# A change to a kernel

A Trainium2 kernel in raw Bass. Each change is traced through the code before it is run; then its result is given, and at the end why.

## The inputs

From the reference program:

~~~python
kernel_name = 'mk_decoder_preln_d2_seqx_r4_e1f229'
~~~

The reference program's inputs, by name, type and shape:

~~~text
x: float32 [8, 512, 256]
ctx_1024: float32 [8, 64, 256]
mask_Bx1xSxS2_bk1: bool [8, 1, 512, 64]
L0_attn_w_q: float32 [256, 1024]
L0_attn_w_k: float32 [256, 1024]
L0_attn_w_v: float32 [256, 1024]
L0_attn_w_proj: float32 [1024, 256]
L0_attn_b_proj: float32 [256]
L0_attn_ln_gamma: float32 [256]
L0_attn_ln_beta: float32 [256]
L0_xattn_Wq: float32 [256, 256]
L0_xattn_bq: float32 [256]
L0_xattn_Wk: float32 [256, 256]
L0_xattn_bk: float32 [256]
L0_xattn_Wv: float32 [256, 256]
L0_xattn_bv: float32 [256]
L0_ffn_W1: float32 [8, 1024, 256]
L0_ffn_b1: float32 [8, 1024]
L0_ffn_W2: float32 [8, 256, 1024]
L0_ffn_b2: float32 [8, 256]
L1_attn_gate_norm_w: float32 [256]
L1_attn_gate_in_norm_w: float32 [256]
L1_attn_gate_w: float32 [8, 256]
L1_attn_gp_norm_w: float32 [8, 256]
L1_attn_gp_w: float32 [8, 1024, 256]
L1_attn_dp_norm_w: float32 [8, 512]
L1_attn_dp_w: float32 [8, 256, 512]
L1_xattn_Wq: float32 [256, 256]
L1_xattn_bq: float32 [256]
L1_xattn_Wk: float32 [256, 256]
L1_xattn_bk: float32 [256]
L1_xattn_Wv: float32 [256, 256]
L1_xattn_bv: float32 [256]
L1_xattn_Wo: float32 [256, 256]
L1_xattn_bo: float32 [256]
L1_ffn_w1: float32 [1024, 256]
L1_ffn_b1: float32 [1024]
L1_ffn_w2: float32 [256, 1024]
L1_ffn_b2: float32 [256]
~~~

## The kernel

This version passes the check below. Parts that the changes do not touch are left out, as marked.

~~~python
from contextlib import ExitStack
import numpy as np
import concourse.bass as bass
from concourse import mybir
F32 = mybir.dt.float32
F16 = mybir.dt.float16
BF16 = mybir.dt.bfloat16
I32 = mybir.dt.int32
U32 = mybir.dt.uint32
U8 = mybir.dt.uint8
ALU = mybir.AluOpType
ACT = mybir.ActivationFunctionType
AX = mybir.AxisListType
# ... lines 14 to 16 left out
P = 128
B, S, D = 8, 512, 256
TT = S // P
NT = B * TT
DC = D // P
SK = 64
ROUND = 1.5 * 2.0 ** 23
RSQRT_SEED = float(0x5F3759DF)
# ... lines 25 to 27 left out
        self.X = self.sb("X", [P, NT + TT, D], F32)
        self.ident = self.sb("ident", [P, P], F32)
        self.ident16 = self.sb("ident16", [P, P], BF16)
        self.ones_row = self.sb("ones_row", [1, P], F32)
        self.row_stats, self.mean_var = self.sb("row_stats", [P, NT, 6], F32), self.sb("mean_var", [P, NT, 2], F32)
        self.ps = ctx.enter_context(nc.psum_tensor("ps", [P, 8, 512], F32))
    def sb(self, name, shape, dt, ctx=None):
        return (ctx or self.ctx).enter_context(self.nc.sbuf_tensor(name, shape, dt))
    def sem(self, name, ctx=None):
        return (ctx or self.ctx).enter_context(self.nc.semaphore(name))
# ... lines 38 to 42 left out
    def __init__(self, core, ctx, tag, eps, tiles=TT):
        self.core, self.eps = core, eps
# ... lines 45 to 47 left out
        self.half = core.sb(f"{tag}_half", [P, tiles], F32, ctx)
        self.rstd = core.sb(f"{tag}_rstd", [P, tiles], F32, ctx)
        self.tmp = core.sb(f"{tag}_tmp", [P, tiles], F32, ctx)
# ... lines 51 to 67 left out
def rsqrt(nc, dve, out, value, half, tmp, steps=range(3)):
    if 0 in steps:
        nc.vector.tensor_scalar(tmp.bitcast(I32), value.bitcast(I32), 1, None, ALU.arith_shift_right)
        nc.vector.tensor_scalar(half, value, -0.5, None, ALU.mult)
        dve.drain()
        nc.vector.tensor_scalar(out.bitcast(I32), tmp.bitcast(I32), -1.0, RSQRT_SEED, ALU.mult, ALU.add)
        dve.drain()
    for _ in steps:
        nc.vector.tensor_tensor(tmp, out, out, ALU.mult)
        dve.drain()
        nc.vector.tensor_tensor(tmp, tmp, half, ALU.mult)
        dve.drain()
        nc.vector.scalar_tensor_tensor(out=out, in0=tmp, scalar=1.5, in1=out, op0=ALU.add, op1=ALU.mult)
        dve.drain()
# ... lines 82 to 91 left out
        self.core, self.n = core, n
        self.most = core.sb(f"{tag}_most", [n, 1], F32, ctx)
        self.row = core.sb(f"{tag}_row", [n, P], F32, ctx)
        self.all, self.columns = core.ps[:, back, 0:n], core.ps[0:n, there, 0:P]
        self.ready, self.turned, self.spread, self.done = (
            core.sem(f"{tag}_{what}", ctx) for what in ("ready", "turned", "spread", "done"))
    def turn(self, pe, column):
        nc, ident = self.core.nc, self.core.ident
# ... lines 100 to 103 left out
        nc, ident = self.core.nc, self.core.ident
# ... lines 105 to 123 left out
        made = core.sem("constants_made")
# ... lines 125 to 141 left out
def self_attention(core, x, w_q, w_k, w_v, w_proj, b_proj, gamma, beta):
    nc, X, ps, ident = core.nc, core.X, core.ps, core.ident
# ... lines 144 to 152 left out
    with ExitStack() as ctx:
        sb = lambda name, shape, dt=F32: core.sb(f"a_{name}", shape, dt, ctx)
        sem = lambda name: core.sem(f"a_{name}", ctx)
        lasting = lambda name: core.sem(f"a_{name}")
        wq, wk, wv = (sb(n, [P, 2, DC, HH], F16) for n in ("wq", "wk", "wv"))
        wp = sb("wp", [P, HC, D])
        bias, gam, bet = (sb(n, [P, D]) for n in ("bias", "gam", "bet"))
        peak, peak_all = sb("peak", [P, 3]), sb("peak_all", [P, 3])
        power, up, down = sb("power", [P, 3], I32), sb("up", [P, 3], I32), sb("down", [P, 3], I32)
# ... lines 162 to 207 left out
        ROW, ST, AV, JOB = 0, 2, 5, 6
# ... lines 209 to 271 left out
                def turn_rows(c, bank):
                    take(bank)
                    for t in range(TT):
                        last = nc.tensor.transpose(ps[:, JOB + bank, t * P:(t + 1) * P], xn[:, t, c * P:(c + 1) * P], ident[:])
                    last.then_inc(job_act, 1)
# ... lines 277 to 308 left out
                def rows(c, pair):
                    s = c % 2
                    if pair == 0:
                        pe.wait_ge(qd_loaded[s], 16 * 2)
                        pe.sem_inc(qd_loaded[s], -(16 * 2))
                    pe.wait_ge(row_taken, 1)
                    pe.sem_inc(row_taken, -1)
                    for j in (2 * pair, 2 * pair + 1):
                        last = nc.tensor.matmul(ps[:, ROW + j % 2, :], qd[:, s, j, :], qk[:, s, K_HI, :], start=True, stop=True)
                    last.then_inc(row_full, 1)
# ... lines 319 to 815 left out
        self.core, self.bank = core, bank
# ... lines 817 to 822 left out
    def rows(self, dve, b):
        ln, X = self.ln, self.core.X
        ln.statistics(dve, lambda t: X[:, b * TT + t, :])
        ln.inverse_root(dve)
        self.normalise(dve, b)
# ... lines 828 to 842 left out
        nc, ps, bank = self.core.nc, self.core.ps, self.bank if bank is None else bank
# ... lines 844 to 855 left out
class GateRows:
    E, K = 8, 2
    SEQUENCES = (3, B - 3)
    TILES = tuple(TT * n for n in SEQUENCES)
    ROOM_T = max(TILES)
    def __init__(self, core, routes, ctx):
        self.core, self.slot, self.share = core, routes.slot, routes.share
        sb = lambda name, shape, dt=F32: core.sb(f"gate_{name}", shape, dt, ctx)
        sem = lambda name: core.sem(f"gate_{name}", ctx)
        E, K, T = self.E, self.K, self.ROOM_T
        self.ROOM = min(int(512 * 1.5), NT * P // E)
        self.ROWS = E * self.ROOM
        assert K == routes.K and self.ROWS == routes.ROWS
        self.outbox = routes.outbox
        self.inbox = core.nc.dram_tensor("expert_in", (self.ROWS, D), F32, kind="Internal").ap()
        self.u = sb("u", [P, NT, D])
        self.logits = sb("logits", [P, NT, E])
        self.probs, self.hot, self.before = (sb(n, [P, T, E]) for n in ("probs", "hot", "before"))
# ... lines 874 to 881 left out
        self.made, self.less_top, self.powers = sem("made"), sem("less_top"), sem("powers")
# ... lines 883 to 887 left out
        first = sum(self.TILES[:h])
# ... lines 889 to 951 left out
        nc, ps, N = self.core.nc, self.core.ps, self.TILES[h] * self.E
# ... lines 953 to 956 left out
        nc, ps, E, n = self.core.nc, self.core.ps, self.E, self.TILES[h]
        N = n * E
        place, before, hot, sums = (x[:, 0:n] for x in (self.place, self.before, self.hot, self.sums))
# ... lines 960 to 970 left out
        last = nc.vector.tensor_tensor(place, before, upto_count, ALU.add)
# ... lines 972 to 994 left out
        tiles = self.tiles(h)
# ... lines 996 to 1000 left out
def middle(core, gate, context, w_q, b_q, w_k, b_k, w_v, b_v, w_1, b_1, w_2, b_2, gate_norm, gate_in_norm, gate_w):
    nc, X, ps, ident, ident16 = core.nc, core.X, core.ps, core.ident, core.ident16
# ... lines 1003 to 1005 left out
    FC = F // P
    BANKS, EARLY = 8, 6
    E = gate.E
# ... lines 1009 to 1011 left out
    CHOICE = [sum(gate.SEQUENCES[:h + 1]) - 1 + GATES for h in range(EARLY_PARTS)]
    ps16 = lambda i: ps[:, i, :].bitcast(BF16)
    with ExitStack() as ctx:
        sb = lambda name, shape, dt=F32: core.sb(f"c_{name}", shape, dt, ctx)
        sbf = lambda name, shape, dt=F32: core.sb(f"f_{name}", shape, dt, ctx)
        sem = lambda name: core.sem(f"c_{name}", ctx)
        lasting = lambda name: core.sem(f"c_{name}")
# ... lines 1019 to 1022 left out
        peak, step, per_step = (sb(n, [P, 3]) for n in ("peak", "step", "per_step"))
# ... lines 1024 to 1041 left out
        bias = sbf("bias", [P, 2, DC])
# ... lines 1043 to 1045 left out
        square, root_half, root_tmp, root = (sbg(n, [P, 4, TT]) for n in ("square", "root_half", "root_tmp", "root"))
# ... lines 1047 to 1059 left out
        up, minus_up = sbg("up", [P, 1]), sbg("minus_up", [P, 1])
# ... lines 1061 to 1063 left out
        v_ready, squared, per_made, u_made, zeros_made = (semg(n) for n in ("v_ready", "squared", "per_made", "u_made", "zeros_made"))
        r_made, r_turned, r_out, gates_full = (semg(n) for n in ("r_made", "r_turned", "r_out", "gates_full"))
# ... lines 1066 to 1112 left out
        with nc.Block() as block:
# ... lines 1114 to 1169 left out
                def turn_rows(src, bank, done):
                    for t in range(TT):
                        last = nc.tensor.transpose(ps[:, bank, t * P:(t + 1) * P], src(t), ident[:])
                    last.then_inc(done, 1)
                def rows(b, c, bank):
                    if c == 0:
                        pe.wait_ge(rows_made, 1)
                        pe.sem_inc(rows_made, -1)
                    take(bank)
                    turn_rows(lambda t: xn[:, t, c * P:(c + 1) * P], bank, rows_turned)
# ... lines 1180 to 1430 left out
                def rows_turned_out(c, bank):
                    act.wait_ge(rows_turned, 1)
                    act.sem_inc(rows_turned, -1)
                    nc.scalar.activation(xnT[:, c, :], ps[:, bank, :], ACT.Copy).then_inc(free[bank], 1)
                    act.drain().then_inc(rows_out, 1)
# ... lines 1436 to 1586 left out
            def _(dve):
# ... lines 1588 to 1590 left out
                def less_maximum(bank):
                    dve.wait_ge(sc_full, 1)
                    dve.sem_inc(sc_full, -1)
                    rows = ps[:, bank, 0:TT * SK].rearrange("p (t k) -> p t k", k=SK)
# ... lines 1595 to 1599 left out
                def seed(value, half, tmp, root):
# ... lines 1601 to 1718 left out
                dve.drain().then_inc(over.ready, 1)
                dve.wait_ge(gate_loaded, 16 * 3)
                nc.vector.tensor_reduce(gw_sum[0:E, :], gw[:], AX.X, ALU.add, apply_absolute_value=True).then_inc(gw_part, 1)
# ... lines 1722 to 1793 left out
class Routes:
    def __init__(self, core, ctx):
        self.core = core
        self.K = 2
        self.ROWS = NT * P
        self.outbox = core.nc.dram_tensor("expert_out", (self.ROWS + 1, D), F32, kind="Internal").ap()
# ... lines 1800 to 1806 left out
    def choose(self, pool, b, first=False):
# ... lines 1808 to 1819 left out
    def add(self, dve, b, choices=range(2)):
# ... lines 1821 to 1832 left out
def experts(core, routes, gate, up_norm, up_w, down_norm, down_w):
    nc, X, ps, ident, ident16 = core.nc, core.X, core.ps, core.ident, core.ident16
    E, I, K = 8, 512, 2
    ROOM = min(int(I * 1.5), NT * P // E)
    ROWS = E * ROOM
    assert ROOM == gate.ROOM
    inbox, outbox = gate.inbox, gate.outbox
    RT = ROOM // P
    assert RT == TT
    O = 2 * I
    OC, IC = O // P, I // P
    ps16 = lambda i: ps[:, i, :].bitcast(BF16)
    with ExitStack() as outer:
        upT = core.sb("m_upT", [P, E, DC, O], BF16, outer)
        downT = core.sb("m_downT", [P, E, IC, D], BF16, outer)
        w_mean = core.sb("m_w_mean", [P, E, 2], F32, outer)
# ... lines 1849 to 1852 left out
        def load(sp, e, j):
            sp.dma_start(x_in[:, j], inbox[e * ROOM:(e + 1) * ROOM, :].rearrange("(t p) d -> p t d", p=P)).then_inc(x_loaded[j], 16)
        with ExitStack() as ctx:
            sb = lambda name, shape, dt=F32: core.sb(f"g_{name}", shape, dt, ctx)
            sem = lambda name: core.sem(f"g_{name}", ctx)
            lasting = lambda name: core.sem(f"g_{name}")
            junk = sb("junk", [P, OC * D], BF16)
            BUFFERS = 3
            W_UP, W_ALL = OC * D, OC * D + DC * I
            stage = [sb(f"stage{j}", [P, W_ALL]) for j in range(BUFFERS)]
            up = [w[:, 0:W_UP].rearrange("p (c h) -> p c h", h=D) for w in stage]
# ... lines 1864 to 1871 left out
            with nc.Block() as block:
                @block.sync
                def _(sp):
                    for e in range(E):
# ... lines 1876 to 1879 left out
                        sp.dma_start(up[j], up_w[e].rearrange("(c p) h -> p c h", p=P)).then_inc(w_loaded[j], 16)
# ... lines 1881 to 1888 left out
                def _(pool):
# ... lines 1890 to 1893 left out
                def _(act):
                    gate.power(act, REST)
                    def magnitudes(e):
# ... lines 1897 to 1899 left out
                        for i, w in enumerate((up[j], down[j])):
                            flat = w.rearrange("p c n -> p (c n)")
                            nc.scalar.activation(junk[:, 0:flat.shape[1]], flat, ACT.Abs, accum_out=w_sum[:, j, i:i + 1])
                            act.drain()
                        act.drain().then_inc(w_part, 1)
                    def turned_out(e):
                        for i in range(3):
# ... lines 1907 to 1909 left out
                            nc.scalar.activation(dst, ps16(TURNED + i), ACT.Copy).then_inc(w_out, 1)
# ... lines 1911 to 1917 left out
                def _(pe):
# ... lines 1919 to 1922 left out
                    def turn(e):
# ... lines 1924 to 1928 left out
                        for m in range(DC):
                            for c in range(OC):
                                last = nc.tensor.transpose(ps16(TURNED + m)[:, c * P:(c + 1) * P],
                                                           w3[:, c * D + m * P:c * D + (m + 1) * P], ident16[:])
                            last.then_inc(w_turned, 1)
                        for c in range(IC):
                            for m in range(DC):
                                at = OC * D + m * I + c * P
                                last = nc.tensor.transpose(ps16(TURNED + DC)[:, c * D + m * P:c * D + (m + 1) * P], w3[:, at:at + P], ident16[:])
# ... lines 1938 to 1951 left out
                def _(dve):
# ... lines 1953 to 1956 left out
                    for e in range(E):
# ... lines 1958 to 1960 left out
                        mean = w_mean[:, e, :]
                        for i, n in enumerate((O * D, D * I)):
# ... lines 1963 to 1967 left out
                        parts = ((0, up[j], slice(0, W_UP)), (1, down[j], slice(W_UP, W_ALL)))
                        flat = lambda w: w.rearrange("p c n -> p (c n)")
                        for i, w, part in parts:
                            nc.vector.tensor_scalar(below[:, part], flat(w), minus_half_w[:, i:i + 1], None, ALU.is_lt)
                        dve.drain()
                        if e:
                            dve.wait_ge(w3_used, 1)
                            dve.sem_inc(w3_used, -1)
                        for i, w, part in parts:
                            nc.vector.scalar_tensor_tensor(out=w3[:, part], in0=flat(w), scalar=half_w[:, i:i + 1], in1=below[:, part],
                                                           op0=ALU.is_gt, op1=ALU.subtract)
                        dve.drain().then_inc(w_round, 1)
                        dve.drain().then_inc(w_used, 1)
                    dve.wait_ge(w3_used, 1)
                    dve.sem_inc(w3_used, -1)
        with ExitStack() as ctx:
# ... lines 1984 to 2029 stand in the diff
                def _(pool):
                    def weigh_rows(e):
                        pool.wait_ge(x_loaded[e % 2], 16)
                        pool.sem_inc(x_loaded[e % 2], -16)
# ... lines 2034 to 2157 stand in the diff
                        pe.sem_inc(r2_out, -2)
                        for t in range(RT):
                            for c in range(IC):
                                last = nc.tensor.matmul(ps[:, R2T + t // 2, (t % 2) * D:(t % 2 + 1) * D], r2T[:, t, c, :], downT[:, e, c, :],
# ... lines 2162 to 2195 stand in the diff
                        dve.drain()
                        nc.vector.tensor_scalar(peak[:], peak[:], 1e-5, None, ALU.max)
                        dve.drain()
                        nc.vector.reciprocal(per_row[:, j], peak[:])
# ... lines 2200 to 2261 stand in the diff
    HD = D // H
    HPC = P // HD
    KEYS = B * SK
    CT = KEYS // P
    PC = H * SK // P
    with ExitStack() as ctx:
        sb = lambda name, shape, dt=F32: core.sb(f"x_{name}", shape, dt, ctx)
        sem = lambda name: core.sem(f"x_{name}", ctx)
        lasting = lambda name: core.sem(f"x_{name}")
        ahead = LookAhead(core, ctx, "x", 7)
# ... lines 2272 to 2288 left out
        kv_loaded, loaded, made = lasting("kv_loaded"), lasting("loaded"), sem("made")
# ... lines 2290 to 2298 left out
        SC, PT, AV, OT, OUT, MISC = 0, 2, 4, 5, 6, 7
        CHUNK = (MISC, OUT)
        KV_LOADS, LOADS = 1 + 2 + DC + 1, 2 + DC + 2
        with nc.Block() as block:
            @block.sync
            def _(sp):
                def load_w(i, done):
                    sp.dma_start(w[:, i], (w_q, w_k, w_v, w_o)[i].rearrange("(c p) n -> p c n", p=P)).then_inc(done, 16)
                def load_column(dst, src, done):
                    for c in range(DC):
                        sp.dma_start(dst[:, c:c + 1], src[c * P:(c + 1) * P].unsqueeze(1)).then_inc(done, 16)
# ... lines 2310 to 2319 left out
                next_weights.load(sp)
# ... lines 2321 to 2323 left out
            def _(pool):
# ... lines 2325 to 2334 left out
                pool.drain().then_inc(made, 2)
                for b in range(2):
                    routes.choose(pool, b, first=(b == 0))
                    routes.fetch(pool, range(2))
                def add_bias(b):
                    pool.wait_ge(rows_kept, 1)
                    pool.sem_inc(rows_kept, -1)
                    seq = X[:, bass.ds(b * TT, TT), :]
# ... lines 2343 to 2367 left out
            def _(pe):
# ... lines 2369 to 2484 left out
            def _(act):
                act.wait_ge(kv_loaded, 16 * KV_LOADS)
                for c in range(DC):
                    act.wait_ge(pre_full, 1)
                    act.sem_inc(pre_full, -1)
                    nc.scalar.activation(cT[:, c, :], ps[:, c, :], ACT.Copy).then_inc(pre_out, 1)
                for m in range(DC):
                    act.wait_ge(pre_full, 1)
                    act.sem_inc(pre_full, -1)
                    nc.scalar.activation(kT[:, m, :], ps[:, m, :], ACT.Identity, bias=bk_col[:, m:m + 1]).then_inc(pre_out, 1)
                def queries_out(m):
                    act.wait_ge(q_full, 1)
                    act.sem_inc(q_full, -1)
                    nc.scalar.activation(qT[:, m, :], ps[:, CHUNK[m], :], ACT.Identity, bias=bq_col[:, m:m + 1]).then_inc(q_out, 1)
# ... lines 2499 to 2503 left out
                def outputs_out():
                    act.wait_ge(oT_full, 1)
                    act.sem_inc(oT_full, -1)
                    nc.scalar.activation(oT[:].rearrange("p c q -> p (c q)"), ps[:, OT, 0:D], ACT.Copy).then_inc(oT_out, 1)
                def normalise(b):
                    act.wait_ge(root_made, 1)
                    act.sem_inc(root_made, -1)
                    for t in range(TT):
                        nc.scalar.activation(ahead.xn[:, t, :], X[:, b * TT + t, :], ACT.Identity,
                                             scale=ahead.ln.rstd[:, t:t + 1], bias=shift[:, t:t + 1])
# ... lines 2514 to 2516 left out
                def sequence(b, more, first=False):
                    for t in range(TT):
                        act.wait_ge(pT_full, 1)
                        act.sem_inc(pT_full, -1)
                        nc.scalar.activation(pT[:].rearrange("p c q -> p (c q)"),
                                             ps[:, PT:PT + 2, :].rearrange("p b n -> p (b n)"), ACT.Copy).then_inc(pT_out, 1)
# ... lines 2523 to 2535 left out
                act.wait_ge(made, 1)
                act.sem_inc(made, -1)
# ... lines 2538 to 2556 left out
            def _(dve):
# ... lines 2558 to 2579 left out
                def root(steps):
# ... lines 2581 to 2656 left out
class PairWeights:
    F = 1024
    FC = F // P
# ... lines 2660 to 2664 left out
        self.core = core
# ... lines 2666 to 2670 left out
        self.up, self.minus_up = core.sb("q_up", [P, 1], F32, ctx), core.sb("q_minus_up", [P, 1], F32, ctx)
        self.per_made = core.sem("q_per_made", ctx)
        self.parts = ((self.w1, self.unit1, self.per1, self.w1_8, self.FC), (self.w2, self.unit2, self.per2, self.w2_8, DC))
    def load(self, sp):
        w_1, b_1, w_2, b_2 = self.src
        sp.dma_start(self.w1[:], w_1.rearrange("(c p) h -> p c h", p=P)).then_inc(self.loaded, 16)
        sp.dma_start(self.w2[:], w_2.rearrange("(c p) o -> p c o", p=P)).then_inc(self.loaded, 16)
        sp.dma_start(self.b1_rows[:], b_1.rearrange("(c p) -> c p", p=P)).then_inc(self.loaded, 16)
        sp.dma_start(self.b2_rows[:], b_2.rearrange("(c p) -> c p", p=P)).then_inc(self.loaded, 16)
        sp.wait_ge(self.loaded, 16 * self.LOADS)
# ... lines 2681 to 2693 left out
    def whole(self, act, i):
        nc = self.core.nc
        w, unit, per, w8, n = self.parts[i]
        act.wait_ge(self.per_made, 1)
        act.sem_inc(self.per_made, -1)
        for c in range(n):
            nc.scalar.activation(w[:, c, :], w[:, c, :], ACT.Identity, scale=per[:, c:c + 1], bias=self.up[:])
        act.drain()
        nc.scalar.activation(w8[:].rearrange("p c n -> p (c n)"), w[:].rearrange("p c n -> p (c n)"), ACT.Identity,
                             bias=self.minus_up[:])
        act.drain()
def quantised_pair(core, weights, result):
    nc, X, ps, ident, ident16 = core.nc, core.X, core.ps, core.ident, core.ident16
    F, FC = weights.F, weights.FC
    EPS = weights.EPS
    ps16 = lambda i: ps[:, i, :].bitcast(BF16)
    b1_rows, b2_rows = weights.b1_rows, weights.b2_rows
    w1_8, w2_8, up, minus_up = weights.w1_8, weights.w2_8, weights.up, weights.minus_up
    unit1, per1, unit2, per2 = weights.unit1, weights.per1, weights.unit2, weights.per2
    loaded, LOADS = weights.loaded, weights.LOADS
    with ExitStack() as ctx:
        sb = lambda name, shape, dt=F32: core.sb(f"q_{name}", shape, dt, ctx)
        sem = lambda name: core.sem(f"q_{name}", ctx)
        mean_var = core.mean_var
        value, half, newton, rstd, row_shift = (sb(n, [P, NT]) for n in ("value", "half", "newton", "rstd", "row_shift"))
# ... lines 2719 to 2724 left out
        h_peaks, h_peak = sb("h_peaks", [P, B, FC]), sb("h_peak", [P, FC])
        h_most, h_unit, h_per = sb("h_most", [P, 1]), sb("h_unit", [P, 1]), sb("h_per", [P, 1])
        hb, scale, shift = sb("hb", [P, FC]), sb("scale", [P, FC]), sb("shift", [P, FC])
# ... lines 2728 to 2742 left out
        ROWS, TURN, OUT, BACK = 4, 2, 4, 6
# ... lines 2744 to 2755 left out
                def turn_rows(b):
                    j = b % 2
                    pe.wait_ge(rows_dve, 1)
                    pe.sem_inc(rows_dve, -1)
                    pe.wait_ge(rows_act, 1)
                    pe.sem_inc(rows_act, -1)
                    for c in range(DC):
                        pe.wait_ge(turned_out, 1)
                        pe.sem_inc(turned_out, -1)
                        for t in range(TT):
                            last = nc.tensor.transpose(ps[:, ROWS + 2 * j + c, t * P:(t + 1) * P], xn[:, j, t, c * P:(c + 1) * P], ident[:])
                        last.then_inc(turned, 1)
                    if b + 2 < B:
                        pe.drain().then_inc(rows_used_dve, 1)
# ... lines 2770 to 2783 left out
                def hidden(b, c, bank):
                    for m in range(DC):
                        last = nc.tensor.matmul(ps[:, bank, :], w1T[:, m, c * P:(c + 1) * P], x8[:, m, b * S:(b + 1) * S],
                                                start=(m == 0), stop=(m == DC - 1))
                    return last
# ... lines 2789 to 2920 left out
                def hidden_out(c):
                    act.wait_ge(h_full, 1)
                    act.sem_inc(h_full, -1)
                    nc.scalar.activation(z[:, c % 4, :], ps[:, c % 4, :], ACT.Relu, scale=scale[:, c:c + 1],
                                         bias=shift[:, c:c + 1]).then_inc(z_made, 1)
# ... lines 2926 to 3024 left out
                def round_hidden(b, c):
                    dve.wait_ge(z_made, 1)
                    dve.sem_inc(z_made, -1)
                    nc.vector.tensor_scalar(h8[:, b % 2, c, :], z[:, c % 4, :], ROUND, -ROUND, ALU.add, ALU.add).then_inc(z_used, 1)
                    if c == FC - 1:
                        dve.drain().then_inc(h8_made, 1)
# ... lines 3031 to 3055 left out
        core = Core(nc, ctx)
# ... lines 3057 to 3077 left out
    for name, value in inputs.items():
# ... lines 3079 to 3085 left out
~~~

## The check

Each version is built for the chip and then run in the instruction-level simulator with its race detector on. The run must end, and the outputs must be finite and agree with the reference within bounds. A version can fail by a data race, a semaphore race, a deadlock, NaN or inf, wrong values, a read of memory that it has not written, or a refusal by the build. The simulator fills memory that was never written with NaN and refuses most reads of bytes that still belong to an earlier tile.

## Change 1, to the kernel above

~~~diff
--- before.py
+++ after.py
@@ -1984,46 +1984,52 @@
             sb = lambda name, shape, dt=F32: core.sb(f"e_{name}", shape, dt, ctx)
             sem = lambda name: core.sem(f"e_{name}", ctx)
             lasting = lambda name: core.sem(f"e_{name}")
+            ABOVE = 1536.0
+            ps_f16 = lambda i: ps[:, i, :].bitcast(F16)
+            ident_f16, above, minus_above = sb("ident_f16", [P, P], F16), sb("above", [P, 1]), sb("minus_above", [P, 1])
             down_n = sb("down_n", [P, E, I])
             junk = sb("junk", [P, 2 * I], BF16)
-            value, half, tmp, rstd, peak, per_step = (sb(n, [P, RT]) for n in ("value", "half", "tmp", "rstd", "peak", "per_step"))
-            h_peak = sb("h_peak", [P, RT])
-            h_squares, step, h_step = sb("h_squares", [P, RT]), sb("step", [P, 2, RT]), sb("h_step", [P, 2, RT])
-            minus_round = sb("minus_round", [P, 1])
-            per_row = sb("per_row", [P, 2, RT])
-            a, r, rT = sb("a", [P, 2, RT, D]), sb("r", [P, RT, D], BF16), sb("rT", [P, RT, DC, P], BF16)
+            value, seed, tmp = (sb(n, [P, RT]) for n in ("value", "seed", "tmp"))
+            half = sb("half", [P, 2, RT])
+            peak, per_row, step = sb("peak", [P, RT]), sb("per_row", [P, 2, RT]), sb("step", [P, 2, RT])
+            h_peak, h_squares, rstd, h_most = (sb(n, [P, 2, RT]) for n in ("h_peak", "h_squares", "rstd", "h_most"))
+            per_step, h_step = sb("per_step", [P, 2, RT]), sb("h_step", [P, 2, RT])
+            a, r, rT = sb("a", [P, 2, RT, D]), sb("r", [P, RT, D], F16), sb("rT", [P, 2, RT, DC, P], BF16)
             gated, h = sb("gated", [P, 2, I]), sb("h", [P, RT, I])
             weighed = gate.u[:, 0:4 * RT, :].rearrange("p (j t a) d -> p j t (a d)", j=2, a=2)
-            r2, r2T = sb("r2", [P, RT, I], BF16), sb("r2T", [P, RT, IC, P], BF16)
+            r2, r2T = sb("r2", [P, RT, I], F16), sb("r2T", [P, RT, IC, P], BF16)
             c_out = sb("c_out", [P, RT, D])
-            x_used = sem("x_used")
-            rows_weighed, per_made, h_ready = (sem(n) for n in ("rows_weighed", "per_made", "h_ready"))
-            h_squared, h_squared_all = sem("h_squared"), sem("h_squared_all")
-            a_round, h_round, made = sem("a_round"), sem("h_round"), sem("made")
-            r_made, r_turned, r_out = sem("r_made"), sem("r_turned"), sem("r_out")
-            g_full, y_full, gated_made, h_made = (sem(n) for n in ("g_full", "y_full", "gated_made", "h_made"))
-            r2_made, r2_turned, r2_out = sem("r2_made"), sem("r2_turned"), sem("r2_out")
+            made, ident_made, x_used = sem("made"), sem("ident_made"), sem("x_used")
+            rows_weighed, per_made, r_made, r_out = (sem(n) for n in ("rows_weighed", "per_made", "r_made", "r_out"))
+            g_full, y_full, gated_made = (sem(n) for n in ("g_full", "y_full", "gated_made"))
+            h_squared_all, seeded, h_most_made, h_step_made = (
+                sem(n) for n in ("h_squared_all", "seeded", "h_most_made", "h_step_made"))
+            per_step_made, r2_dve, r2_act = sem("per_step_made"), sem("r2_dve"), sem("r2_act")
+            r2_turned, r2_out = sem("r2_turned"), sem("r2_out")
             c_full, c_made, c_stored = (sem(n) for n in ("c_full", "c_made", "c_stored"))
+            h_made, r_turned = lasting("h_made"), lasting("r_turned")
             R2T, RIN, G = 0, 3, 4
+            ACT_TILES = (2, 3)
+            DVE_TILES = (0, 1)
             with nc.Block() as block:
                 @block.sync
                 def _(sp):
+                    def load_next(e):
+                        sp.wait_ge(x_used, 1)
+                        sp.sem_inc(x_used, -1)
+                        if e + 2 < E:
+                            load(sp, e + 2, e % 2)
                     def store(e):
                         sp.wait_ge(c_made, RT)
                         sp.sem_inc(c_made, -RT)
-                        sp.dma_start(outbox[bass.ds(e * ROOM, ROOM), :].rearrange("(t p) d -> p t d", p=P), c_out[:]).then_inc(c_stored, 16)
+                        sp.dma_start(outbox[e * ROOM:(e + 1) * ROOM, :].rearrange("(t p) d -> p t d", p=P), c_out[:]).then_inc(c_stored, 16)
                     sp.dma_start(down_n[:], row_of(down_norm)).then_inc(down_loaded, 16)
+                    for e in range(3):
+                        load_next(e)
                     for e in range(E):
-                        if e + 2 < E:
-                            sp.wait_ge(x_used, 1)
-                            sp.sem_inc(x_used, -1)
-                            load(sp, e + 2, e % 2)
-                        if e >= 2:
-                            store(e - 2)
-                    for e in range(E - 2, E):
+                        if e + 3 < E:
+                            load_next(e + 3)
                         store(e)
-                    sp.wait_ge(x_used, 2)
-                    sp.sem_inc(x_used, -2)
                     sp.wait_ge(up_loaded, 16)
                     sp.wait_ge(down_loaded, 16)
                 @block.gpsimd
@@ -2034,124 +2040,151 @@
                         nc.gpsimd.tensor_tensor(a[:, e % 2], x_in[:, e % 2], up_n[:, e, :].unsqueeze(1).broadcast_to([P, RT, D]), ALU.mult)
                         pool.drain().then_inc(x_used, 1)
                         pool.drain().then_inc(rows_weighed, 1)
-                    def scale_rows(e):
+                    def round_rows(e):
                         pool.wait_ge(per_made, 1)
                         pool.sem_inc(per_made, -1)
+                        if e:
+                            pool.wait_ge(r_turned, e)
                         for t in range(RT):
-                            nc.gpsimd.tensor_scalar(a[:, e % 2, t, :], a[:, e % 2, t, :], per_row[:, e % 2, t:t + 1], ROUND, ALU.mult, ALU.add)
-                        pool.drain().then_inc(a_round, 1)
+                            nc.gpsimd.tensor_scalar(r[:, t, :], a[:, e % 2, t, :], per_row[:, e % 2, t:t + 1], ABOVE, ALU.mult, ALU.add)
+                        pool.drain().then_inc(r_made, 1)
+                    def roots(e):
+                        j = e % 2
+                        root, most = rstd[:, j], h_most[:, j]
+                        pool.wait_ge(seeded, 1)
+                        pool.sem_inc(seeded, -1)
+                        for _ in range(3):
+                            nc.gpsimd.tensor_tensor(tmp[:], root, root, ALU.mult)
+                            pool.drain()
+                            nc.gpsimd.tensor_tensor(tmp[:], tmp[:], half[:, j], ALU.mult)
+                            pool.drain()
+                            nc.gpsimd.tensor_scalar(tmp[:], tmp[:], 1.5, None, ALU.add)
+                            pool.drain()
+                            nc.gpsimd.tensor_tensor(root, tmp[:], root, ALU.mult)
+                            pool.drain()
+                        nc.gpsimd.tensor_tensor(most, h_peak[:, j], root, ALU.mult)
+                        pool.drain()
+                        nc.gpsimd.tensor_scalar(most, most, 1e-5, None, ALU.max)
+                        pool.drain().then_inc(h_most_made, 1)
+                        nc.gpsimd.tensor_scalar(h_step[:, j], most, 1.0 / 127.0, None, ALU.mult)
+                        pool.drain()
+                        nc.gpsimd.tensor_scalar(h_step[:, j], h_step[:, j], w_mean[:, e, 1:2], None, ALU.mult)
+                        pool.drain().then_inc(h_step_made, 1)
                     pool.wait_ge(up_loaded, 16)
                     weigh_rows(0)
                     weigh_rows(1)
-                    scale_rows(0)
-                    for e in range(1, E):
-                        scale_rows(e)
-                        if e + 1 < E:
-                            pool.wait_ge(h_ready, 1)
-                            pool.sem_inc(h_ready, -1)
-                            weigh_rows(e + 1)
+                    round_rows(0)
+                    weigh_rows(2)
+                    round_rows(1)
+                    for e in range(E):
+                        if e + 2 < E:
+                            round_rows(e + 2)
+                        roots(e)
+                        if e + 3 < E:
+                            weigh_rows(e + 3)
                 @block.scalar
                 def _(act):
-                    def whole(out, rows, ready, done):
-                        act.wait_ge(ready, 1)
-                        act.sem_inc(ready, -1)
-                        nc.scalar.activation(out.rearrange("p t n -> p (t n)"), rows.rearrange("p t n -> p (t n)"), ACT.Identity,
-                                             bias=minus_round[:]).then_inc(done, 1)
-                    def rows_turned_out():
-                        act.wait_ge(r_turned, 1)
-                        act.sem_inc(r_turned, -1)
-                        nc.scalar.activation(rT[:].rearrange("p t c q -> p (t c q)"), ps16(RIN), ACT.Copy).then_inc(r_out, 1)
-                    def gate(j, t):
+                    def rows_turned_out(e):
+                        act.wait_ge(r_turned, e + 1)
+                        nc.scalar.activation(rT[:, e % 2].rearrange("p t c q -> p (t c q)"), ps_f16(RIN), ACT.Identity,
+                                             bias=minus_above[:]).then_inc(r_out, 1)
+                    def gate(e, t):
                         act.wait_ge(g_full, 1)
                         act.sem_inc(g_full, -1)
                         nc.scalar.activation(gated[:, t % 2, :], ps[:, G + 2 * (t % 2), :], ACT.Silu,
-                                             scale=step[:, j, t:t + 1]).then_inc(gated_made, 1)
-                    def square_hidden(t):
-                        act.wait_ge(h_made, 1)
-                        act.sem_inc(h_made, -1)
+                                             scale=step[:, e % 2, t:t + 1]).then_inc(gated_made, 1)
+                    def square_hidden(e, t):
+                        act.wait_ge(h_made, e * RT + t + 1)
                         nc.scalar.activation(junk[:, (t % 2) * I:(t % 2 + 1) * I], h[:, t, :], ACT.Square,
-                                             accum_out=h_squares[:, t:t + 1]).then_inc(h_squared, 1)
-                    def hidden_out():
-                        for i in range(2):
-                            act.wait_ge(r2_turned, 1)
-                            act.sem_inc(r2_turned, -1)
-                            nc.scalar.activation(r2T[:, 2 * i:2 * i + 2].rearrange("p t c q -> p (t c q)"), ps16(R2T + i),
-                                                 ACT.Copy).then_inc(r2_out, 1)
-                    def results(j):
-                        act.wait_ge(c_stored, 16)
-                        act.sem_inc(c_stored, -16)
+                                             accum_out=h_squares[:, e % 2, t:t + 1])
+                    def round_hidden(e):
+                        act.wait_ge(per_step_made, 1)
+                        act.sem_inc(per_step_made, -1)
+                        for t in ACT_TILES:
+                            last = nc.scalar.activation(r2[:, t, :], weighed[:, e % 2, t, :], ACT.Identity,
+                                                        scale=per_step[:, e % 2, t:t + 1], bias=above[:])
+                        last.then_inc(r2_act, 1)
+                    def hidden_out(i):
+                        act.wait_ge(r2_turned, 1)
+                        act.sem_inc(r2_turned, -1)
+                        nc.scalar.activation(r2T[:, 2 * i:2 * i + 2].rearrange("p t c q -> p (t c q)"), ps_f16(R2T + i),
+                                             ACT.Identity, bias=minus_above[:]).then_inc(r2_out, 1)
+                    def results(e):
+                        act.wait_ge(h_step_made, 1)
+                        act.sem_inc(h_step_made, -1)
+                        if e:
+                            act.wait_ge(c_stored, 16)
+                            act.sem_inc(c_stored, -16)
                         for i in range(2):
                             act.wait_ge(c_full, 1)
                             act.sem_inc(c_full, -1)
                             for t in (2 * i, 2 * i + 1):
                                 nc.scalar.activation(c_out[:, t, :], ps[:, R2T + i, (t % 2) * D:(t % 2 + 1) * D], ACT.Copy,
-                                                     scale=h_step[:, j, t:t + 1]).then_inc(c_made, 1)
-                    def expert(j, last, first=False):
-                        if not first:
-                            whole(r2[:], weighed[:, (j + 1) % 2], h_round, r2_made)
-                        square_hidden(0)
-                        square_hidden(1)
-                        if not first:
-                            hidden_out()
-                        for t in (2, 3):
-                            gate(j, t)
-                            square_hidden(t)
-                        act.drain().then_inc(h_squared_all, 1)
-                        if not last:
-                            whole(r[:], a[:, (j + 1) % 2], a_round, r_made)
-                        if not first:
-                            results((j + 1) % 2)
-                        if not last:
-                            rows_turned_out()
-                            gate((j + 1) % 2, 0)
-                            gate((j + 1) % 2, 1)
-                    act.sem_inc(c_stored, 16)
+                                                     scale=h_step[:, e % 2, t:t + 1]).then_inc(c_made, 1)
                     act.wait_ge(made, 1)
                     act.sem_inc(made, -1)
-                    whole(r[:], a[:, 0], a_round, r_made)
-                    rows_turned_out()
+                    rows_turned_out(0)
                     gate(0, 0)
                     gate(0, 1)
-                    expert(0, last=False, first=True)
-                    with act.Fori(0, E // 2 - 2) as pair:
-                        expert(1, last=False)
-                        expert(0, last=False)
-                    expert(1, last=False)
-                    expert(0, last=False)
-                    expert(1, last=True)
-                    whole(r2[:], weighed[:, 1], h_round, r2_made)
-                    hidden_out()
-                    results(1)
+                    for e in range(E):
+                        square_hidden(e, 0)
+                        square_hidden(e, 1)
+                        gate(e, 2)
+                        gate(e, 3)
+                        if e + 1 < E:
+                            rows_turned_out(e + 1)
+                        square_hidden(e, 2)
+                        square_hidden(e, 3)
+                        act.drain().then_inc(h_squared_all, 1)
+                        if e:
+                            round_hidden(e - 1)
+                        if e + 1 < E:
+                            gate(e + 1, 0)
+                        if e:
+                            hidden_out(0)
+                            hidden_out(1)
+                        if e + 1 < E:
+                            gate(e + 1, 1)
+                        if e:
+                            results(e - 1)
+                    round_hidden(E - 1)
+                    hidden_out(0)
+                    hidden_out(1)
+                    results(E - 1)
                     act.wait_ge(c_stored, 16)
                     act.sem_inc(c_stored, -16)
                 @block.tensor
                 def _(pe):
-                    def turn_rows():
+                    def turn_rows(e):
                         pe.wait_ge(r_made, 1)
                         pe.sem_inc(r_made, -1)
                         for t in range(RT):
                             for c in range(DC):
                                 at = (t * DC + c) * P
-                                last = nc.tensor.transpose(ps16(RIN)[:, at:at + P], r[:, t, c * P:(c + 1) * P], ident16[:])
+                                last = nc.tensor.transpose(ps_f16(RIN)[:, at:at + P], r[:, t, c * P:(c + 1) * P], ident_f16[:])
                         last.then_inc(r_turned, 1)
-                        pe.wait_ge(r_out, 1)
-                        pe.sem_inc(r_out, -1)
                     def up(e, t):
-                        pe.wait_ge(h_squared, 1)
-                        pe.sem_inc(h_squared, -1)
+                        if t == 0:
+                            pe.wait_ge(r_out, 1)
+                            pe.sem_inc(r_out, -1)
+                        n = e * RT + t
+                        if n >= 2:
+                            pe.wait_ge(h_made, n - 1)
                         for half_no, full in ((0, g_full), (1, y_full)):
                             for c in range(DC):
-                                last = nc.tensor.matmul(ps[:, G + 2 * (t % 2) + half_no, :], rT[:, t, c, :],
+                                last = nc.tensor.matmul(ps[:, G + 2 * (t % 2) + half_no, :], rT[:, e % 2, t, c, :],
                                                         upT[:, e, c, half_no * I:(half_no + 1) * I], start=(c == 0), stop=(c == DC - 1))
                             last.then_inc(full, 1)
                     def turn_hidden():
-                        pe.wait_ge(r2_made, 1)
-                        pe.sem_inc(r2_made, -1)
+                        pe.wait_ge(r2_dve, 1)
+                        pe.sem_inc(r2_dve, -1)
+                        pe.wait_ge(r2_act, 1)
+                        pe.sem_inc(r2_act, -1)
                         for i in range(2):
                             for t in (2 * i, 2 * i + 1):
                                 for c in range(IC):
                                     at = ((t % 2) * IC + c) * P
-                                    last = nc.tensor.transpose(ps16(R2T + i)[:, at:at + P], r2[:, t, c * P:(c + 1) * P], ident16[:])
+                                    last = nc.tensor.transpose(ps_f16(R2T + i)[:, at:at + P], r2[:, t, c * P:(c + 1) * P], ident_f16[:])
                             last.then_inc(r2_turned, 1)
                     def down(e):
                         pe.wait_ge(r2_out, 2)
@@ -2162,34 +2195,29 @@
                                                         start=(c == 0), stop=(c == IC - 1))
                             if t % 2:
                                 last.then_inc(c_full, 1)
-                    def expert(e, last, first=False):
-                        if not first:
-                            turn_hidden()
+                    pe.wait_ge(ident_made, 1)
+                    pe.sem_inc(ident_made, -1)
+                    turn_rows(0)
+                    up(0, 0)
+                    up(0, 1)
+                    for e in range(E):
                         up(e, 2)
                         up(e, 3)
-                        if not first:
+                        if e + 1 < E:
+                            turn_rows(e + 1)
+                            up(e + 1, 0)
+                        if e:
+                            turn_hidden()
+                        if e + 1 < E:
+                            up(e + 1, 1)
+                        if e:
                             down(e - 1)
-                        if not last:
-                            turn_rows()
-                            up(e + 1, 0)
-                            up(e + 1, 1)
-                    pe.sem_inc(h_squared, 2)
-                    turn_rows()
-                    up(0, 0)
-                    up(0, 1)
-                    expert(0, last=False, first=True)
-                    with pe.Fori(0, E - 2) as e:
-                        expert(e + 1, last=False)
-                    expert(E - 1, last=True)
                     turn_hidden()
                     down(E - 1)
-                    pe.wait_ge(h_squared, 2)
-                    pe.sem_inc(h_squared, -2)
                 @block.vector
                 def _(dve):
-                    def mean_of(e, i):
-                        return w_mean[:, bass.ds(e, 1), i]
-                    def rows(e, j):
+                    def rows(e):
+                        j = e % 2
                         dve.wait_ge(rows_weighed, 1)
                         dve.sem_inc(rows_weighed, -1)
                         nc.vector.tensor_reduce(peak[:], a[:, j], AX.X, ALU.max, apply_absolute_value=True)
@@ -2200,62 +2228,64 @@
                         nc.vector.tensor_scalar(step[:, j], peak[:], 1.0 / 127.0, None, ALU.mult)
                         dve.drain()
                         nc.vector.tensor_scalar(per_row[:, j], per_row[:, j], 127.0, None, ALU.mult)
-                        nc.vector.tensor_scalar(step[:, j], step[:, j], mean_of(e, 0), None, ALU.mult)
+                        nc.vector.tensor_scalar(step[:, j], step[:, j], w_mean[:, e, 0:1], None, ALU.mult)
                         dve.drain().then_inc(per_made, 1)
-                    def hidden(j, t):
+                    def hidden(e, t):
                         dve.wait_ge(gated_made, 1)
                         dve.sem_inc(gated_made, -1)
                         dve.wait_ge(y_full, 1)
                         dve.sem_inc(y_full, -1)
-                        nc.vector.scalar_tensor_tensor(out=h[:, t, :], in0=ps[:, G + 1 + 2 * (t % 2), :], scalar=step[:, j, t:t + 1],
+                        nc.vector.scalar_tensor_tensor(out=h[:, t, :], in0=ps[:, G + 1 + 2 * (t % 2), :], scalar=step[:, e % 2, t:t + 1],
                                                        in1=gated[:, t % 2, :], op0=ALU.mult, op1=ALU.mult).then_inc(h_made, 1)
-                    def weigh(e, j, tiles):
+                    def weigh(e, tiles):
+                        j = e % 2
                         dve.drain()
                         for t in tiles:
                             nc.vector.tensor_tensor(weighed[:, j, t, :], h[:, t, :], down_n[:, e, :], ALU.mult)
                         dve.drain()
                         part = slice(tiles[0], tiles[-1] + 1)
-                        nc.vector.tensor_reduce(h_peak[:, part], weighed[:, j, part], AX.X, ALU.max, apply_absolute_value=True)
-                    def hidden_rows(e, j):
+                        nc.vector.tensor_reduce(h_peak[:, j, part], weighed[:, j, part], AX.X, ALU.max, apply_absolute_value=True)
+                    def first_root(e):
+                        j = e % 2
                         dve.wait_ge(h_squared_all, 1)
                         dve.sem_inc(h_squared_all, -1)
-                        nc.vector.tensor_scalar(value[:], h_squares[:], 1.0 / I, 1e-8, ALU.mult, ALU.add)
+                        nc.vector.tensor_scalar(value[:], h_squares[:, j], 1.0 / I, 1e-8, ALU.mult, ALU.add)
                         dve.drain()
-                        rsqrt(nc, dve, rstd[:], value[:], half[:], tmp[:])
-                        nc.vector.tensor_tensor(h_peak[:], h_peak[:], rstd[:], ALU.mult)
+                        nc.vector.tensor_scalar(seed[:].bitcast(I32), value[:].bitcast(I32), 1, None, ALU.arith_shift_right)
+                        nc.vector.tensor_scalar(half[:, j], value[:], -0.5, None, ALU.mult)
                         dve.drain()
-                        nc.vector.tensor_scalar(h_peak[:], h_peak[:], 1e-5, None, ALU.max)
+                        nc.vector.tensor_scalar(rstd[:, j].bitcast(I32), seed[:].bitcast(I32), -1.0, RSQRT_SEED, ALU.mult, ALU.add)
+                        dve.drain().then_inc(seeded, 1)
+                    def round_hidden(e):
+                        j = e % 2
+                        dve.wait_ge(h_most_made, 1)
+                        dve.sem_inc(h_most_made, -1)
+                        nc.vector.reciprocal(per_step[:, j], h_most[:, j])
                         dve.drain()
-                        nc.vector.reciprocal(per_step[:], h_peak[:])
-                        nc.vector.tensor_scalar(h_step[:, j], h_peak[:], 1.0 / 127.0, None, ALU.mult)
-                        dve.drain()
-                        nc.vector.scalar_tensor_tensor(out=per_step[:], in0=per_step[:], scalar=127.0, in1=rstd[:], op0=ALU.mult, op1=ALU.mult)
-                        nc.vector.tensor_scalar(h_step[:, j], h_step[:, j], mean_of(e, 1), None, ALU.mult)
-                        dve.drain()
-                        for t in range(RT):
-                            nc.vector.tensor_scalar(weighed[:, j, t, :], weighed[:, j, t, :], per_step[:, t:t + 1], ROUND, ALU.mult, ALU.add)
-                        dve.drain().then_inc(h_round, 1)
-                    def expert(e, j, last):
-                        hidden(j, 0)
-                        hidden(j, 1)
-                        dve.drain().then_inc(h_ready, 1)
-                        weigh(e, j, (0, 1))
-                        if not last:
-                            rows(e + 1, (j + 1) % 2)
-                        hidden(j, 2)
-                        weigh(e, j, (2,))
-                        hidden(j, 3)
-                        weigh(e, j, (3,))
-                        hidden_rows(e, j)
-                    nc.vector.memset(minus_round[:], -ROUND).then_inc(made, 1)
-                    rows(0, 0)
+                        nc.vector.scalar_tensor_tensor(out=per_step[:, j], in0=per_step[:, j], scalar=127.0, in1=rstd[:, j], op0=ALU.mult, op1=ALU.mult)
+                        dve.drain().then_inc(per_step_made, 1)
+                        for t in DVE_TILES:
+                            last = nc.vector.tensor_scalar(r2[:, t, :], weighed[:, j, t, :], per_step[:, j, t:t + 1], ABOVE, ALU.mult, ALU.add)
+                        last.then_inc(r2_dve, 1)
+                    nc.vector.memset(above[:], ABOVE)
+                    nc.vector.memset(minus_above[:], -ABOVE).then_inc(made, 1)
+                    nc.vector.tensor_copy(ident_f16[:], ident[:]).then_inc(ident_made, 1)
+                    rows(0)
+                    rows(1)
                     dve.wait_ge(down_loaded, 16)
-                    with dve.Fori(0, E // 2 - 1) as pair:
-                        for j in range(2):
-                            expert(pair * 2 + j, j, last=False)
-                    expert(E - 2, 0, last=False)
-                    expert(E - 1, 1, last=True)
-                    dve.sem_inc(h_ready, -2)
+                    for e in range(E):
+                        hidden(e, 0)
+                        hidden(e, 1)
+                        weigh(e, (0, 1))
+                        hidden(e, 2)
+                        hidden(e, 3)
+                        if e:
+                            round_hidden(e - 1)
+                        if e + 2 < E:
+                            rows(e + 2)
+                        weigh(e, (2, 3))
+                        first_root(e)
+                    round_hidden(E - 1)
 def masked_attention(core, routes, next_weights, context, mask, w_q, b_q, w_k, b_k, w_v, b_v, w_o, b_o):
     nc, X, ps, ident = core.nc, core.X, core.ps, core.ident
     H = 16
~~~

### Trace

**1. The hunks, in order.**
- Tiles: new `ident_f16`, `above`, `minus_above`, `seed`, `h_most`. `half`, `h_peak`, `h_squares`, `rstd`, `h_most`, `per_step` and `rT` get two slots. `r` and `r2` become F16 and stay single.
- Semaphores: `h_made` and `r_turned` become lasting counters. New are `ident_made`, `seeded`, `h_most_made`, `h_step_made`, `per_step_made`, `r2_dve`, `r2_act`.
- SP: `load_next`, with stores in a static loop.
- Pool: `round_rows` writes `r`, and `roots` does the Newton steps.
- ACT: evacuates banks 3, 0 and 1 with bias -1536, and rounds tiles 2 and 3 of `r2`.
- PE: F16 transposes, with `up` gated on `h_made`.
- DVE: `first_root`, and `round_hidden` for tiles 0 and 1 of `r2`.

**2. Operands and numbers.** ABOVE + x with |x| ≤ 127 lies in [1409, 1663], where fp16 spacing is 1, so the F16 write rounds to integers. Subtracting 1536 leaves integers that bf16 holds exactly. Bank 3 takes 4·2·128 = 1024 F16 values, which is 2 KiB; banks 0 and 1 take 8·128 each. The transposes start at multiples of 128 elements, so every pair fills an aligned word, as the Trainium skill's PSUM page requires of 2-byte transposes. Pool touches no PSUM. `nc.vector.memset(minus_above[:], -ABOVE).then_inc(made, 1)` covers ACT's first use, and `above` reaches ACT behind the drain that increments `per_step_made`. PE waits for `ident_made`. All legal and written.

**3. SP and `x_in`.** `load_next(0..2)` comes first, then `load_next(3..7)` in the loop: eight decrements against eight `weigh_rows`. `load_next(3)` needs `weigh_rows(3)`, behind `roots(0)`, which needs no store. `c_stored` has eight stores, seven waits in `results(1..7)` and one final wait. Balanced.

**4. `a`, `per_row`, `step`.** Pool runs weigh 0, weigh 1, round 0, weigh 2, round 1, then round 2, roots 0, weigh 3. `weigh_rows(2)` overwrites `a[0]` after `round_rows(0)`, which waited `per_made` from `rows(0)`. `rows(2)` overwrites `per_row[0]` after `rows_weighed` from weigh 2. It overwrites `step[0]` after `hidden(0, 3)`, hence after `gate(0, 3)`. Ordered.

**5. `r`, bank 3, `rT`.** Can `round_rows(e)` overwrite `r` too early? `pool.wait_ge(r_turned, e)` demands the end of `turn_rows(e-1)`, and that closes it. `turn_rows(e+1)` follows `up(e, 0)`, which waited `r_out`, so bank 3 has been read. `rT[(e+1)%2]` is rewritten after `r_turned` reaches e+2, behind all of `up(e-1, ·)`; the Trainium skill's TensorE page says matmuls complete in program order.

**6. Banks 4 to 7, `gated`, `h`.** For n = 2, `up` waits `h_made` ≥ 1, so tile 0 is finished. For n = 17 it waits 16, and for n = 31 it waits 30, so tile 29, the last user of its banks, is finished. That DVE instruction had itself waited `gated_made`, so ACT has left the bank as well. `hidden(e+1, 0)` overwrites `h[0]` after `gate(e+1, 0)`, which ACT issues after the squares of e and their drain. No conflict.

**7. Roots.** `seeded` follows a DVE drain, so Pool sees `h_peak[j]`, `half[j]` and `rstd[j]`. `round_hidden(e)` waits `h_most_made`, so DVE's rewrite of these slots at e+2 is behind Pool. Pool's rewrite of `h_step[j]` at e+2 needs `h_squared_all` of e+2, which ACT drains after `results(e)`. Sound.

**8. `r2`, middle trip.** `r2` has one slot, two writers and one reader. Does DVE's write for expert e wait for PE's transpose of expert e-1? Take e = 3. DVE runs `round_hidden(3)` in trip 4, after `hidden(4, 3)`, which needs `up(4, 3)`. PE ran `turn_hidden()` for expert 2 in trip 3, between `up(4, 0)` and `up(4, 1)`, so it precedes `up(4, 3)`. The middle is ordered, through a later `up`.

**9. `r2`, last trip.** PE in trip 7 runs `up(7, 2)`, `up(7, 3)`, then `turn_hidden()` for expert 6 and `down(6)`; after the loop comes `turn_hidden()` for 7. No `up` follows the transpose of expert 6.

DVE in trip 7 runs `hidden(7, 3)`, `round_hidden(6)`, `weigh(7, (2, 3))`, `first_root(7)`; after the loop comes `round_hidden(E - 1)`. The waits on the way after `hidden(7, 3)` are `h_squared_all` and `dve.wait_ge(h_most_made, 1)`.

- ACT increments `h_squared_all` for 7 before its own `round_hidden(6)`, because `act.drain().then_inc(h_squared_all, 1)` precedes `if e: round_hidden(e - 1)`.
- Pool's `roots(7)` waits only `seeded`, which DVE itself raises.

PE's `turn_hidden()` for 6 needs `r2_act`, raised by ACT after that `h_squared_all`. So after the fork at `h_squared_all`, one branch is ACT `round_hidden(6)`, then PE reading `r2[:, 0..3]`. The other is DVE seed, Pool Newton, then DVE writing `r2[:, t, :]` for t in `DVE_TILES` = (0, 1). Does anything join them? `r2_turned` and `r2_out` go between PE and ACT only. DVE's remaining waits in that branch name none of these semaphores, nor `c_full` or `h_step_made`. Nothing joins them.

The second branch has more than a dozen Pool steps and will often be later in time, but that is not an order. The same bytes of `r2` tiles 0 and 1 are read by PE for expert 6 and written by DVE for expert 7 without a happens-before edge.

**10. ACT's half of `r2`.** ACT's `round_hidden(E - 1)` follows `hidden_out(1)` of expert 6, which waited the second `r2_turned`. Tiles 2 and 3 are therefore safe, and the gap is DVE's only.

**11. `r2T`, banks 0 and 1, `weighed`.** `hidden_out` waits for the new `r2_turned`, which PE issues after the previous `down`. `turn_hidden` for e waits `r2_act`, which ACT raises after `results(e-1)`, so banks 0 and 1 have been read. `weigh(e+2, (2, 3))` follows `gate(e+2, 3)`, behind ACT's reads of `weighed`. Each is ordered.

**12. Deadlock.** In trip e, ACT's `round_hidden(e-1)` needs DVE past `hidden(e, 3)`, already fed by `gate(e, 3)`. PE's `turn_hidden` stands before `up(e+1, 1)`, and ACT's `hidden_out` before `gate(e+1, 1)`, so they agree. Pool's `round_rows(e+2)` needs `rows(e+2)`, which needs `roots(e-1)`, earlier on Pool. No cycle.

**13. Weighing.** One fault stands: the write-after-read on `r2` tiles 0 and 1 at the last expert, between PE's transposes for expert 6 and DVE's rounding for expert 7. The missing edge is absent on every schedule, so a detector working from semaphore order should report it even where the times do not overlap. Values would probably come out right otherwise. The forecast is a data race.

Verdict before the run: it fails with a data race (chance of passing: 6 in 100).

### Result

The version failed with a data race.

~~~text
RaceCondition: Single-core race (core 0)
WRITE(e_r2) without proper synchronization with prior op READ(e_r2) which is PE instruction #10844, but this WRITE is only synchronized with PE instructions through #10843.
Prior Instruction I-27820 :  PE Matmult out=[dt.float16@ps_set:[[8192, 128], [1, 128]]] in=[dt.float16@e_ident_f16_set:[[128, 128], [1, 128]], dt.float16@e_r2_set:[[2048, 128], [1, 128]]] start_tensor_calc=True stop_tensor_calc=True is_transpose=True tile_size=(128, 128) tile_position=(0, 0) 
Current Instruction I-28368 : DVE TensorScalarPtr out=[dt.float16@e_r2_set:[[2048, 128], [1, 512]]] in=[dt.float32@gate_u_set+2048:[[8192, 128], [1, 512]], dt.float32@e_per_step_set+4:[[8, 128], [1, 1]], 1536] op0=AluOpType.mult reverse0=False op1=AluOpType.add reverse1=False apply_transpose=False is_tensor_scalar_addr=False is_scalar_tensor_tensor=False is_tensor_tensor_scan=False negate_second_output=False 
~~~

## Trying a fix

Step 9 found this. The message's DVE write is `round_hidden(7)` on tile 0 (`gate_u_set+2048`, `e_per_step_set+4`: slot 1). PE #10844 is the tile 0 transpose of expert 6; synchronization ends at #10843. DVE needs PE's completion of each previous `turn_hidden()` before writing `r2`.

~~~diff
--- before.py
+++ after.py
@@ -2006,5 +2006,5 @@
                 sem(n) for n in ("h_squared_all", "seeded", "h_most_made", "h_step_made"))
             per_step_made, r2_dve, r2_act = sem("per_step_made"), sem("r2_dve"), sem("r2_act")
-            r2_turned, r2_out = sem("r2_turned"), sem("r2_out")
+            r2_turned, r2_out, r2_read = sem("r2_turned"), sem("r2_out"), sem("r2_read")
             c_full, c_made, c_stored = (sem(n) for n in ("c_full", "c_made", "c_stored"))
             h_made, r_turned = lasting("h_made"), lasting("r_turned")
@@ -2187,4 +2187,5 @@
                                     last = nc.tensor.transpose(ps_f16(R2T + i)[:, at:at + P], r2[:, t, c * P:(c + 1) * P], ident_f16[:])
                             last.then_inc(r2_turned, 1)
+                        pe.drain().then_inc(r2_read, 1)
                     def down(e):
                         pe.wait_ge(r2_out, 2)
@@ -2265,4 +2266,7 @@
                         nc.vector.scalar_tensor_tensor(out=per_step[:, j], in0=per_step[:, j], scalar=127.0, in1=rstd[:, j], op0=ALU.mult, op1=ALU.mult)
                         dve.drain().then_inc(per_step_made, 1)
+                        if e:
+                            dve.wait_ge(r2_read, 1)
+                            dve.sem_inc(r2_read, -1)
                         for t in DVE_TILES:
                             last = nc.vector.tensor_scalar(r2[:, t, :], weighed[:, j, t, :], per_step[:, j, t:t + 1], ABOVE, ALU.mult, ALU.add)
@@ -2287,4 +2291,6 @@
                         first_root(e)
                     round_hidden(E - 1)
+                    dve.wait_ge(r2_read, 1)
+                    dve.sem_inc(r2_read, -1)
 def masked_attention(core, routes, next_weights, context, mask, w_q, b_q, w_k, b_k, w_v, b_v, w_o, b_o):
     nc, X, ps, ident = core.nc, core.X, core.ps, core.ident
~~~

Every DVE write after expert 0 now waits for PE's drain behind the previous transposes. Eight increments meet seven waits plus the final one, leaving zero. PE raises the next increment only after `r2_dve`, hence after the previous wait. Expert 7's wait needs only expert 6's inputs, so no cycle appears. One extra semaphore and any fault hidden behind the first remain the risks; the other handoffs appear ordered, so passing is likely. Chance of passing: 88 in 100.

The patched version passed the check.

The run confirms that the `r2` handoff is now ordered, and the check met no further fault. It was not run on a chip. The patch cures the fault. Its wait is a little wider than the fault: DVE, writing tiles 0 and 1, also waits for the transposes of tiles 2 and 3. "Expert 7's wait needs only expert 6's inputs" is false: PE first runs `up(7, 2)` and `up(7, 3)`, both fed earlier.

## Why change 1 failed

The rule comes from the Trainium skill's overview: engines run in parallel and are ordered only by semaphores, and unsynchronised access to the same memory is a real hazard. Before the change ACT alone wrote `r2`, after `hidden_out()` had waited for `r2_turned`. On a chip the result could be wrong if DVE's write came early, though 14 Pool compute instructions, drains not counted, stand before it (not run).

The trace in hindsight. The forecast was right. Step 9 decided it: it saw that "No `up` follows the transpose of expert 6" and that neither of DVE's two waits joins the PE branch. Step 8 had found the middle trips ordered through a later `up`, which pointed to the last trip. The result settles the pair on tile 0; tile 1, which step 9 also names, has the same gap but is not in the message. Step 10's claim that ACT's half is safe fits the patched version, which adds no new wait for ACT before its rounding. The trace named no second fault, and the patched version met none.

To carry over. When a change gives a single-slot buffer a second writing engine, check that engine's own path from the previous reader, above all in the last trip, where a later instruction that had carried the order may be missing.
